# Forward pass of four hybrid layers: state-space, attention and expert blocks

A Trainium2 kernel in Tile, and a series of changes to it. Each change is traced through the code, then its result is given.

The kernel keeps the residual `c.x` and the transposed normalised tokens `c.xnT` on chip and runs four layers over four sequences of 512 tokens. Each layer is a set of Python generators that `weave` interleaves by their progress, and `c.step()` after every piece issues deferred transposes queued by `layernorm`. In `full_attention`, 64 head-and-sequence steps form `q` and `k`, after the first four with `SevenProducts` (seven block products instead of eight, accumulating in PSUM banks), then scores and softmax, transposes one step behind and values two steps behind. PSUM banks come from three tags, "mm" with four slots, "tr" and "acc" with two each. Data dependencies are ordered by the framework from the access history, and `keep_in_program_order` fixes the order of chosen instructions.

## The inputs

The reference program's inputs, by name, type and shape:

~~~text
L0_attn_hidden_states: float32 [4, 512, 256]
L0_attn_W_in: float32 [4384, 256]
L0_attn_conv_w: float32 [2304, 4]
L0_attn_conv_b: float32 [2304]
L0_attn_dt_bias: float32 [32]
L0_attn_A_log: float32 [32]
L0_attn_D_param: float32 [32]
L0_attn_norm_w: float32 [2048]
L0_attn_W_out: float32 [256, 2048]
L0_ffn_w_gate: float32 [1024, 256]
L0_ffn_w_up: float32 [1024, 256]
L0_ffn_w_down: float32 [256, 1024]
L1_attn_wq_a: float32 [256, 192]
L1_attn_q_a_ln_w: float32 [192]
L1_attn_wq_b: float32 [192, 3072]
L1_attn_wkv_a: float32 [256, 128]
L1_attn_kv_a_ln_w: float32 [64]
L1_attn_wkv_b: float32 [64, 4096]
L1_attn_wo: float32 [2048, 256]
L1_ffn_W_q: float32 [256, 128]
L1_ffn_keys: float32 [2, 64, 64]
L1_ffn_down_embed: float32 [512, 256]
L1_ffn_up_embed: float32 [512, 256]
L1_ffn_gate_w: float32 [256, 1024]
L1_ffn_up_w: float32 [256, 1024]
L1_ffn_down_w: float32 [1024, 256]
L2_attn_Wq: float32 [256, 256]
L2_attn_bq: float32 [256]
L2_attn_Wkv: float32 [32, 256]
L2_attn_bkv: float32 [32]
L2_ffn_gate_w: float32 [8, 256]
L2_ffn_wg: float32 [8, 256, 128]
L2_ffn_wu: float32 [8, 256, 128]
L2_ffn_wd: float32 [8, 128, 256]
L2_ffn_sg: float32 [256, 256]
L2_ffn_su: float32 [256, 256]
L2_ffn_sd: float32 [256, 256]
L3_attn_W_Q: float32 [16, 256, 128]
L3_attn_W_K: float32 [16, 256, 128]
L3_attn_W_V: float32 [16, 256, 128]
L3_attn_W_O: float32 [16, 128, 256]
L3_attn_b_Q: float32 [16, 128]
L3_attn_b_K: float32 [16, 128]
L3_attn_b_V: float32 [16, 128]
L3_attn_b_O: float32 [256]
L3_ffn_router_w: float32 [8, 256]
L3_ffn_gate_w: float32 [8, 512, 256]
L3_ffn_up_w: float32 [8, 512, 256]
L3_ffn_down_w: float32 [8, 256, 512]
~~~

## The kernel

This version passes the check below. Parts that the changes do not touch are left out, as marked.

~~~python
from contextlib import ExitStack
import numpy as np
import concourse.bass as bass
import concourse.tile as tile
from concourse import mybir
F32 = mybir.dt.float32
U32 = mybir.dt.uint32
I32 = mybir.dt.int32
AF = mybir.ActivationFunctionType
ALU = mybir.AluOpType
AX = mybir.AxisListType
P = 128
NB, SEQ, DM = 4, 512, 256
NT = NB * SEQ
NTILE = NT // P
TPB = SEQ // P
NEG = -1.0e30
C_ID, C_LE, C_GT, C_ONE, C_NEG, C_DUP, C_IOTA, C_LOW = (
    0, 128, 256, 384, 512, 640, 768, 832,
)
C_END = 896
class Ctx:
    def __init__(self, tc, stack):
# ... lines 24 to 26 left out
        pool = lambda name, **kw: stack.enter_context(tc.tile_pool(name=name, **kw))
# ... lines 28 to 31 left out
    def tile(self, pool, shape, tag, dtype=F32, **kw):
        self.n += 1
        return pool.tile(shape, dtype, tag=tag, name=f"{tag}_{self.n}", **kw)
    def ps(self, tag="mm"):
        return self.tile(self.psum, [P, 512], tag, bufs={"mm": 4, "tr": 2, "acc": 2}[tag])
    def unit(self, src):
        w = self.tile(self.weights, [P, 3072], "wu")
        self.nc.sync.dma_start(w[:, : src.shape[1]], src)
        return w
    def parts(self, n, then):
        self.users, self.then = dict.fromkeys(range(NB), n), then
    def part_done(self, b):
        self.users[b] -= 1
        if self.users[b] == 0:
            self.then(b)
    def step(self, all_of_it=False):
        for item in list(self.later):
            item[0] -= 1
            if all_of_it or item[0] <= 0:
                self.later.remove(item)
                item[1]()
    def settle(self, b):
        for item in list(self.later):
            if item[2] == b:
                self.later.remove(item)
                item[1]()
def v3(ap, b):
    return ap.rearrange("p (a b) -> p a b", b=b)
def rsqrt(c, pool, out, in_, scale):
    s = c.tile(pool, list(in_.shape), "rsq")
    c.nc.scalar.activation(s, in_, AF.Sqrt, bias=c.eps, scale=scale)
    c.nc.vector.reciprocal(out, s)
def layernorm(c, b, tokens=None):
    nc, pool = c.nc, c.ln
    c.eps = c.eps5
    mv = c.tile(pool, [P, TPB, 2], "mv")
    for t in range(TPB):
        st = c.tile(pool, [P, 6], "st", bufs=2)
        nc.vector.bn_stats(out=st, in_=c.x[:, b * TPB + t, :])
        nc.vector.bn_aggr(out=mv[:, t, :], in_=st)
    rstd = c.tile(pool, [P, TPB], "rstd")
    rsqrt(c, pool, rstd, mv[:, :, 1], 1.0)
    xns = []
    for t in range(TPB):
        xn = c.tile(pool, [P, DM], "xn", bufs=4)
# ... lines 77 to 93 left out
    c.later.append([8, turn, b])
def project(c, out, w, cols, tokens):
    for d in range(2):
        c.nc.tensor.matmul(
            out, lhsT=w[:, d, cols], rhs=c.xnT[:, d, tokens], start=(d == 0), stop=(d == 1)
        )
def project_tokens(c, out, w, cols, tokens):
    for d in range(2):
        c.nc.tensor.matmul(
            out, lhsT=c.xnT[:, d, tokens], rhs=w[:, d, cols], start=(d == 0), stop=(d == 1)
        )
def add_scaled(c, t, part, w=None):
    x = c.x[:, t, :]
    if w is None:
        return c.nc.vector.tensor_add(x, part, x)
    return c.nc.vector.scalar_tensor_tensor(x, part, w, x, ALU.mult, ALU.add)
def add_pair(c, t, parts):
    x = c.x[:, t : t + 2, :]
    c.nc.vector.tensor_add(x, parts, x)
def silu_times(c, pool, out, gate, other):
    sg = c.tile(pool, [P, SEQ], "sg", bufs=2)
    c.nc.scalar.activation(sg, gate, AF.Tanh, scale=0.5)
    c.nc.vector.scalar_tensor_tensor(sg, sg, 1.0, gate, ALU.add, ALU.mult)
    c.nc.vector.scalar_tensor_tensor(out, sg, 0.5, other, ALU.mult, ALU.mult)
# ... lines 118 to 120 left out
):
    nc = c.nc
    per = n // split
    for u, src in enumerate(srcs, first):
# ... lines 125 to 128 left out
        for b in seqs:
# ... lines 130 to 132 left out
            for k in range(n):
# ... lines 134 to 137 left out
                h = c.tile(pool, [P, SEQ], "hT", bufs=bufs)
# ... lines 139 to 141 left out
                else:
                    sg = c.tile(pool, [P, SEQ], "sg", bufs=2)
# ... lines 144 to 165 left out
HALF = SEQ // 2
# ... lines 167 to 181 left out
class Tokens:
    def __init__(self, c, pool):
        self.c = c
        self.sums = c.tile(pool, [P, 4, NB, HALF], "token_sums")
        self.ready = set()
# ... lines 187 to 201 left out
class SevenProducts:
    LEFT = (0, 1, 6, 2, 3, 4, 5)
    RIGHT = (0, 1, 2, 6, 3, 4, 5)
    def __init__(self, c, pool, left, right, out, shape, tags=("mm", "mm", "mm"), swap=False, bufs=6):
        self.c, self.pool, self.out, self.shape, self.tags = c, pool, out, shape, tags
        self.left, self.right, self.swap, self.bufs = left, right, swap, bufs
        self.n = int(np.prod(shape))
    def product(self, bank, k, first, last=False):
        l, r = self.left[self.LEFT[k - 1]], self.right[self.RIGHT[k - 1]]
        lhsT, rhs = (r, l) if self.swap else (l, r)
        self.c.tc.keep_in_program_order(
            self.c.nc.tensor.matmul(bank, lhsT=lhsT, rhs=rhs, start=first, stop=True, skip_group_check=not first,)
        )
    def bank(self, k):
        flat = self.c.ps(self.tags[k])[:, : self.n]
        return flat if len(self.shape) == 1 else v3(flat, self.shape[1])
    def copied(self, bank):
        r = self.c.tile(self.pool, [P, *self.shape], "part", bufs=self.bufs)
        self.c.nc.scalar.copy(r, bank)
        return r
    def p1(self):
        self.a = self.bank(0)
        self.product(self.a, 1, True)
        self.r1 = self.copied(self.a)
    def p5(self):
        self.b = self.bank(1)
        self.product(self.b, 5, True)
        self.r5 = self.copied(self.b)
    def p2(self):
        bank = self.bank(2)
        self.product(bank, 2, True, True)
        self.out(0, bank, self.r1)
    def p6(self):
        self.product(self.a, 6, False)
        self.r6 = self.copied(self.a)
    def p3(self):
        self.product(self.b, 3, False, True)
        self.out(1, self.b, self.r6)
    def p7(self):
        self.product(self.a, 7, False)
        self.out(3, self.a, self.r5)
    def p4(self):
        self.product(self.a, 4, False, True)
        self.out(2, self.a, None)
class SevenProductGlus:
    def __init__(self, c, sums, tokens, srcs, factor):
        self.c, self.sums, self.tokens, self.srcs, self.factor = c, sums, tokens, srcs, factor
        self.units = {}
    def load(self, u):
        c = self.c
        w = c.unit(self.srcs[u])
        wg, wu = v3(w[:, :1024], 512), v3(w[:, 1024:2048], 512)
        s = c.tile(self.sums, [P, 4, 512], "unit_sums", bufs=2)
        self.units[u] = left_sums(
            c, [s[:, k, :] for k in range(4)],
            [[wu[:, 0, :], wu[:, 1, :]], [wg[:, 0, :], wg[:, 1, :]]],
        ), v3(w[:, 2048:], DM)
    def start(self, u, p, k, hT):
        c, nc, pool = self.c, self.c.nc, self.pool
        ups = {}
        def hidden(half, gate):
            sg = c.tile(pool, [P, 2, HALF], "sg", bufs=2)
            nc.scalar.activation(sg, gate, AF.Silu)
            h = c.tile(pool, [P, SEQ], "hT", bufs=14)
            nc.vector.tensor_mul(v3(h, HALF), sg, ups[half])
            hT[half].append(h)
        def out(which, bank, part):
            if which == 2:
                return hidden(0, bank)
            y = c.tile(pool, [P, 2, HALF], "whole", bufs=5)
# ... lines 272 to 291 left out
    def pieces(self, pool):
        self.pool = pool
        n_units = len(self.srcs)
        order = [(u, p, k) for u in range(n_units) for p in range(NB // 2) for k in range(4)]
        last, jobs = None, []
        for n in range(len(order) + 6):
            now = None
            if n < len(order):
                u, p, k = order[n]
                if (p, k) == (1, 0) and u + 1 < n_units:
                    self.load(u + 1)
                if k == 0:
                    hT = [[], []]
                now = self.start(u, p, k, hT), u, p, k, hT
                now[0].p1()
                yield 0.87
            if last:
                last[0].p7()
                yield 0.87
            if now:
                now[0].p5()
                yield 0.87
                now[0].p2()
                yield 0.87
            if last:
                last[0].p4()
                yield 0.87
            for _ in range(2):
                if jobs:
                    self.down(*jobs.pop(0))
                    yield 1.74
            if now:
                now[0].p6()
                yield 0.87
                now[0].p3()
                yield 0.87
            if last and last[3] == 3:
                jobs += [(*last[1:3], half, j, last[4]) for half in range(2) for j in range(4)]
            last = now
def weave(c, *streams, flush=True):
    live = [[start * total, total, gen] for gen, total, start in streams]
    while live:
        s = min(live, key=lambda s: s[0] / s[1])
        cost = next(s[2], None)
        if cost is None:
            live.remove(s)
        else:
            s[0] += cost
        c.step()
    if flush:
        c.step(True)
def mamba_pieces(c, a, ws, open_pool):
    nc, tc = c.nc, c.tc
    HG, HD = 8, 64
# ... lines 346 to 354 left out
    dt = c.tile(keep, wide, "dt")
    after = c.tile(keep, wide, "after")
    etot = c.tile(keep, wide, "etot")
    eye = c.tile(keep, [P, HG, P], "eye")
    nc.gpsimd.tensor_copy(eye, c.ident[:, None, :].to_broadcast([P, HG, P]))
    own = c.tile(dram, [NTILE, 32, P], "own")
    since = c.tile(dram, [NTILE, 32, P], "since")
    def causal_conv(pool, src, k, out):
        y = c.tile(pool, [P, SEQ], "cy", bufs=2)
# ... lines 364 to 372 left out
    def time_steps():
        wide_tile = lambda tag: c.tile(pool, wide, tag)
# ... lines 375 to 384 left out
        expA = c.tile(keep, [P, 32], "expA")
# ... lines 386 to 404 left out
        for b in range(NB):
# ... lines 406 to 411 left out
            rows = c.tile(pool, [P, TPB, P], "sq")[:, :2, :]
# ... lines 413 to 425 left out
    def load_in(i):
        w_in[i] = c.tile(pg2, [P, 2048], "w_in")
        nc.sync.dma_start(w_in[i], a["m_units"][i % 4][:, :2048])
    def sequence(b):
        tokens = slice(b * SEQ, (b + 1) * SEQ)
        BT = c.tile(pb, [P, SEQ], "BT", bufs=1)
        CT = c.tile(pb, [P, SEQ], "CT")
# ... lines 433 to 443 left out
        Btok = c.tile(pb, [P, TPB, P], "Btok")
        CB = c.tile(pb, [P, TPB, P], "CB")
        nc.scalar.copy(Btok, v3(pt, P))
        nc.scalar.copy(CB, v3(pcb, P))
        acc = c.tile(pb, [P, TPB, DM], "acc")
        ssq = c.tile(pb, [P, TPB, 2, P], "ssq", bufs=1)
        seqs[b] = CT, Btok, CB, acc, ssq
        yield 1.3
    def group(i, k):
        b, g = i // 4, i % 4
        tokens = slice(b * SEQ, (b + 1) * SEQ)
        if k == 0:
            if i < 15:
                load_in(i + 1)
            wo = c.tile(pg2, [P, 4, DM], "wo")
# ... lines 459 to 461 left out
            groups[i] = (
                w_in.pop(i), wo, c.tile(pg2, [P, 4, SEQ], "xc"), c.tile(pg2, [P, 4, SEQ], "sg")
# ... lines 464 to 473 left out
    def decays(i, t):
        G = c.tile(pool, [P, HG, P], "G", bufs=3)
# ... lines 476 to 481 left out
    def products(n):
        flat = Gs[n // 4, n % 4].rearrange("p h t -> p (h t)")
        tc.keep_in_program_order(nc.vector.tensor_tensor_scan(
            flat, flat, eye.rearrange("p h t -> p (h t)"), 0.0, ALU.mult, ALU.add
        ))
    def before(i, t):
# ... lines 488 to 491 left out
        G = Gs.pop((i, t))
# ... lines 493 to 495 left out
        xdt = c.tile(pool, [P, 512], "xdt")
        nc.vector.tensor_mul(v3(xdt, HD), v3(pt, HD), by_head(dt[:, tt, hs]))
        eb = None
        xD = c.tile(pool, [P, 4, P], "xD")
        for k in range(4):
            nc.scalar.mul(xD[:, k, :], xc[:, k, cols], d_par[:, 4 * g + k : 4 * g + k + 1])
        if t > 0:
            eb = c.tile(pool, [P, 4, P], "eb")
# ... lines 504 to 509 left out
    def before_gpsimd(i, t):
# ... lines 511 to 517 left out
        if t < TPB - 1:
            chunk[2] = xw = c.tile(pool, [P, 512], "xw")
# ... lines 520 to 523 left out
    def within(i, t):
# ... lines 525 to 528 left out
        y = c.tile(pool, [P, 4, P], "y", bufs=3)
        if t > 0:
            S = state[i]
# ... lines 532 to 540 left out
        if t < TPB - 1:
            pst = c.ps()
            nc.tensor.matmul(pst, lhsT=Btok[:, t, :], rhs=xw, start=True, stop=True)
            if t == 0:
                S = state[i] = c.tile(pool, [P, 512], "S")
# ... lines 546 to 559 left out
        sq = c.tile(pool, [P, 4, P], "sq")
# ... lines 561 to 567 left out
    def project_out(i, t, y, sq):
# ... lines 569 to 576 left out
        if i == 15:
            if t == 0:
                sums.append(c.tile(pb, [P, TPB], "sums", bufs=1))
# ... lines 580 to 590 left out
        if g == 3 and t == TPB - 1:
# ... lines 592 to 601 left out
            rs = c.tile(pb, [P, TPB], "rs")
# ... lines 603 to 651 left out
def first_loads(c, a, x_in, con, ws, unit):
    nc = c.nc
    load = nc.sync.dma_start
    def tokens(lo, hi):
        load(
            c.x[:, lo:hi, :], x_in[lo * P : hi * P, :].rearrange("(t p) d -> p t d", p=P)
        )
    def chunks(k):
        part = lambda v: v[:, :2048].rearrange("p (m j) -> p m j", j=512)[:, :, k * P : (k + 2) * P]
        load(part(unit), part(a["g0_units"][0]))
    tokens(0, 2)
# ... lines 663 to 672 left out
def layer0(c, a, x_in, con):
    with ExitStack() as stack:
        open_pool = lambda name, bufs, **kw: stack.enter_context(
            c.tc.tile_pool(name=name, bufs=bufs, **kw)
        )
        c.weights = open_pool("m_w", 1)
        unit = c.tile(c.weights, [P, 3072], "wu")
        ws = c.tile(open_pool("m_ws", 1), [P, 762], "ws")
# ... lines 681 to 685 left out
        def glu_units():
            same = dict(bufs=5, out_tag="tr")
            yield from glu_pieces(c, glu, [unit], loaded=True, last=False, **same)
            yield from glu_pieces(c, glu, [a["g0_units"][1]], first=1, **same)
            yield from glu_pieces(
                c, glu, [a["g1_units"][0]], last=False, seqs=[0, 1], bufs=5, out_tag="mm"
            )
        c.parts(2, lambda b: layernorm(c, b, c.xn[b * SEQ : (b + 1) * SEQ, :]))
        weave(
            c,
# ... lines 696 to 698 left out
def late_mask(c, pool, sign=-1.0):
    late = c.tile(pool, [P, SEQ], "late")
    c.nc.vector.memset(late[:, : SEQ - P], 0.0)
    c.nc.vector.tensor_scalar_mul(late[:, SEQ - P :], c.neg, sign)
    return late
def exp_scores(c, pool, late, q, k, i, total, scale=1.0, kept=lambda ins: ins, **kw):
    nc = c.nc
    n = (i + 1) * P
    sc = c.ps()[:, :n]
    kept(nc.tensor.matmul(sc, lhsT=q[:, i * P : n], rhs=k[:, :n], start=True, stop=True))
    pr = c.tile(pool, [P, n], f"pr{i}", **kw)
    nm = c.tile(pool, [P, 1], "nm", bufs=4)
    nc.vector.tensor_tensor_reduce(
        out=pr, in0=sc, in1=late[:, SEQ - n :], scale=scale, scalar=-NEG,
        op0=ALU.add, op1=ALU.min, accum_out=nm,
    )
    nc.scalar.activation(pr, pr, AF.Exp, bias=nm, scale=-1.0, accum_out=total)
    return pr
def heads_out(c, zT, wo, b):
    for t in range(TPB):
# ... lines 719 to 725 left out
def latent_pieces(c, a, keep, open_pool):
    nc, tc = c.nc, c.tc
    QL, KL = 192, 64
    scale = 192.0 ** -0.5
    ws = c.unit(a["l_small"])
    wa = v3(ws[:, :768], 384)
    qa0 = c.tile(keep, [P, NT], "qa0")
    qa1 = c.tile(keep, [P, NT], "qa1")
    kf = c.tile(keep, [P, 2, NT], "kf")
    cv = c.tile(keep, [P, NTILE, KL], "cv")
    late = late_mask(c, keep)
    tab = c.tile(keep, [P, 2 * SEQ], "tab")
    nc.scalar.dma_start(tab, a["l_tab"])
    cosq, sinq = tab[:, :SEQ], tab[:, SEQ:]
    kv_w = c.tile(keep, [P, 1], "kv_w")
# ... lines 741 to 744 left out
    def carry(g):
# ... lines 746 to 760 left out
        wl0 = c.tile(pool, [P, 256], "wl0")
        wl1 = c.tile(pool, [P, 256], "wl1")
        wz = c.tile(pool, [P, 2, DM], "wz")
# ... lines 764 to 767 left out
    def queries(p):
# ... lines 769 to 772 left out
        tokens = slice(b * SEQ, (b + 1) * SEQ)
        cols = slice(pair * P, (pair + 1) * P)
        pe, pl = c.ps(), c.ps()
        nc.tensor.matmul(pe, lhsT=wpe0[:, cols], rhs=qa0[:, tokens], start=True, stop=False)
# ... lines 777 to 779 left out
        pes, psw = (c.tile(pool, [P, SEQ], n, bufs=1) for n in ("pes", "psw"))
# ... lines 781 to 783 left out
        qf = c.tile(pool, [P, 2, SEQ], "qf")
# ... lines 785 to 788 left out
    def rotate(pes, psw, qf):
        pec = c.tile(pool, [P, SEQ], "pec", bufs=1)
# ... lines 791 to 794 left out
    def probabilities(s, i):
        p, h = s // 2, s % 2
        b = p // 2 % 4
        if i == 0:
            totals[s] = c.tile(pool, [P, TPB], "total")
        rinv = totals[s]
        prs[s].append(exp_scores(
            c, pool, late, qfs[p][:, h, :], kf[:, h, b * SEQ : (b + 1) * SEQ], i, rinv[:, i : i + 1]
        ))
        if i >= TPB - 2:
            done = slice(0, i + 1) if i < TPB - 1 else slice(i, i + 1)
            nc.vector.reciprocal(rinv[:, done], rinv[:, done])
            for j in range(TPB)[done]:
                nc.scalar.mul(prs[s][j], prs[s][j], rinv[:, j : j + 1])
    def turned(s, j):
        pt = c.ps("tr")
        n = SEQ - j * P
        for i in range(j, TPB):
            nc.tensor.transpose(
                pt[:, (i - j) * P : (i - j + 1) * P], prs[s][i][:, j * P : (j + 1) * P], c.ident
            )
        copy = nc.scalar.copy if j % 2 else nc.vector.tensor_copy
        return lambda: copy(PTs[s][:, START[j] : START[j] + n], pt[:, :n])
    START = (0, 512, 896, 1152)
    qfs, prs, totals, PTs, zTs = {}, {}, {}, {}, {}
    rope = c.tile(pool, [P, SEQ], "psw", bufs=1)
    nc.scalar.dma_start(rope, a["l_rope"])
    lats = []
    def latents(b):
        if b < 2:
            rooms = [c.tile(pool, [P, 1280], "PT")[:, :1024]]
        elif b == 2:
            rooms = [c.tile(pool, [P, SEQ], "zT", bufs=3) for _ in range(2)]
        else:
            rooms = [c.tile(pool, [P, 2, SEQ], "qf").rearrange("p a b -> p (a b)")]
# ... lines 830 to 858 left out
    ms = v3(c.tile(pool, [P, 256], "wl0")[:, : 2 * NTILE], NTILE)
    for b in range(NB):
        tokens = slice(b * SEQ, (b + 1) * SEQ)
        lats.append(latents(b))
        for t in range(TPB):
# ... lines 864 to 868 left out
            sq = c.tile(pool, [P, QL + KL], "pr1")
# ... lines 870 to 880 left out
        rot = c.tile(pool, [P, SEQ], "pr3")
# ... lines 882 to 885 left out
    rs = v3(c.tile(pool, [P, 256], "wl1")[:, : 2 * NTILE], NTILE)
# ... lines 887 to 904 left out
    for s in range(65):
        if s < 64:
            prs[s] = []
        for i in range(TPB):
            if s < 64:
                probabilities(s, i)
            if s > 0:
                if i == 0:
                    PTs[s - 1] = c.tile(pool, [P, 1280], "PT")
# ... lines 914 to 941 left out
        zTs[pair] = c.tile(pool, [P, SEQ], "zT", bufs=3)
# ... lines 943 to 958 left out
def product_key_pieces(c, a, keep, pool, dram, xn):
    nc, tc = c.nc, c.tc
    NP, K, NK, NE = NTILE // 2, 8, 64, 512
    w = c.tile(keep, [P, 512], "pw")
    nc.sync.dma_start(w, a["p_unit"])
    wq, keys = v3(w[:, :256], P), v3(w[:, 256:], P)
    routed = c.tile(dram, [NP, 2 * P, 2, K], "routed")
    ids = c.tile(keep, [P, NTILE, K], "ids", U32)
    sm = c.tile(keep, [P, NTILE, K], "sm")
    for T in range(NP):
# ... lines 969 to 972 left out
        qT = c.tile(pool, [P, 256], "qT")
# ... lines 974 to 980 left out
        route = c.tile(pool, [P, 4, NK], "route")
        nc.scalar.copy(route, v3(pr, NK))
        yield 0.3
        mv = c.tile(pool, [P, 4, K], "mv")
        mi = c.tile(pool, [P, 4, K], "mi", U32)
# ... lines 986 to 990 left out
        mif = c.tile(pool, [P, 4, K], "mif")
# ... lines 992 to 994 left out
        sums = c.tile(pool, pairs, "sums")
        pair_id = c.tile(pool, pairs, "pair_id")
# ... lines 997 to 1003 left out
        top = c.tile(pool, [P, 2, K], "top")
        pk = c.tile(pool, [P, 2, K], "pk", U32)
# ... lines 1006 to 1009 left out
        pkf = c.tile(pool, [P, 2, K], "pkf")
        nc.vector.tensor_copy(pkf, pk)
        yield 1.0
        both = c.tile(pool, [P, 2, 2, K], "both")
        for half in range(2):
            hit = c.tile(pool, [P, K, NK], "hit")
# ... lines 1016 to 1028 left out
        tot = c.tile(pool, [P, 2], "tot")
# ... lines 1030 to 1034 left out
        turned = c.tile(pool, [P, 2, 2, K], "turned")
# ... lines 1036 to 1039 left out
    def gather(t, k):
        if k == 0:
            tok[t] = c.tile(pool, [P, DM], "tok", bufs=2)
            nc.sync.dma_start(tok[t], xn[t * P : (t + 1) * P, :])
        e = c.tile(pool, [P, 2 * DM], "e", bufs=8)
# ... lines 1045 to 1049 left out
    def dot_product(t, k):
        if k == 0:
            dots[t] = c.tile(pool, [P, K], "dot", bufs=2)
        prod = c.tile(pool, [P, DM], "prod")
        tc.keep_in_program_order(nc.vector.tensor_tensor_reduce(
            out=prod, in0=rows[t, k][:, :DM], in1=tok[t], scale=1.0, scalar=0.0,
            op0=ALU.mult, op1=ALU.add, accum_out=dots[t][:, k : k + 1],
        ))
# ... lines 1058 to 1060 left out
    for t in range(NTILE):
# ... lines 1062 to 1064 left out
        act = c.tile(pool, [P, K], "act")
        nc.scalar.activation(act, dots[t], AF.Tanh, scale=0.5)
        nc.vector.scalar_tensor_tensor(act, act, 1.0, dots[t], ALU.add, ALU.mult)
        nc.vector.tensor_mul(act, act, sm[:, t, :])
        yield 0.5
        for k in range(K):
            add_scaled(c, t, rows[t, k][:, DM:], act[:, k : k + 1])
            if k == K - 1 and t % TPB == TPB - 1:
                c.part_done(t // TPB)
            yield 0.5
            if t + 1 < NTILE:
                gather(t + 1, k)
def layer1(c, a, xn, following):
    with ExitStack() as stack, ExitStack() as right:
        def pool_of(name, bufs, stack=stack, **kw):
            return stack.enter_context(c.tc.tile_pool(name=name, bufs=bufs, **kw))
# ... lines 1081 to 1083 left out
        keep = pool_of("l_keep", 1)
        latent = latent_pieces(c, a, keep, lambda: pool_of("l_h", 2))
        def glu_units():
            same = dict(tanh=True, bufs=5)
            yield from glu_pieces(c, glu, [a["g1_units"][0]], last=False, seqs=[2, 3], **same)
            yield from glu_pieces(c, glu, [a["g1_units"][1]], first=1, **same)
        def room():
            right.close()
            following.first()
            yield 1.0
            yield from following.routing(0)
        weave(
            c,
            (latent, 457.0, 0.0),
            (product_key_pieces(c, a, p_keep, p_t, dram, xn), 237.0, 0.02),
            (glu_units(), 126.0, 0.0),
            (room(), 270.0, 0.915),
            flush=False,
        )
def full_attention(c, a, sums, tokens):
    nc, tc = c.nc, c.tc
    scale = 128.0 ** -0.5
    with ExitStack() as stack:
        keep, pool = (
            stack.enter_context(tc.tile_pool(name=name, bufs=bufs, side="right"))
            for name, bufs in (("f_keep", 1), ("f_h", 2))
        )
        bias = c.tile(keep, [P, 48 + DM], "bias")
        nc.sync.dma_start(bias, a["f_small"])
        late = late_mask(c, keep, 1.0)
        units = {}
        def load(g):
            w = c.unit(a["f_units"][g])
            wq, wk, wv = (v3(w[:, i * 1024 : (i + 1) * 1024], 512) for i in range(3))
            wo = c.tile(pool, [P, 4, DM], "wo")
            nc.sync.dma_start(wo, v3(a["f_out"][g], DM))
            s = c.tile(sums, [P, 4, 512], "unit_sums", bufs=2)
            qk = left_sums(
                c, [s[:, k, :] for k in range(4)],
                [[wq[:, 0, :], wq[:, 1, :]], [wk[:, 0, :], wk[:, 1, :]]],
            )
            units[g] = [qk, wv, None, wo, w]
        def value_sums(g):
            wv = units[g][1]
            s = c.tile(pool, [P, 4, DM], "value_sums", bufs=1)
            units[g][2] = left_sums(
                c, [s[:, k, :] for k in range(4)],
                [[wv[:, d, half * DM : (half + 1) * DM] for d in range(2)] for half in range(2)],
            )
        def projections(n):
            g, b, h = n // 16, n // 4 % 4, n % 4
            hh = 4 * g + h
            q, k = c.tile(pool, [P, SEQ], "q"), c.tile(pool, [P, SEQ], "k")
            def out(which, bank, part):
                to = (q, k)[which // 2][:, which % 2 * HALF : (which % 2 + 1) * HALF]
                col = which // 2 * 16 + hh
                shift = bias[:, col : col + 1]
                if part is None:
                    nc.scalar.activation(to, bank, AF.Identity, bias=shift)
                else:
                    nc.vector.scalar_tensor_tensor(to, bank, shift, part, ALU.add, ALU.add)
            left = [v[:, h * P : (h + 1) * P] for v in units[g][0]]
            right = [v[:, 0, :] for v in tokens.right(b)]
            return q, k, SevenProducts(c, pool, left, right, out, (HALF,))
        def plain_projections(h):
            wq, wk = (v3(units[0][4][:, i * 1024 : (i + 1) * 1024], 512) for i in range(2))
            q, k = c.tile(pool, [P, SEQ], "q"), c.tile(pool, [P, SEQ], "k")
            cols = slice(h * P, (h + 1) * P)
            def keys():
                pk = c.ps()
                project(c, pk, wk, cols, slice(0, SEQ))
                nc.scalar.activation(k, pk, AF.Identity, bias=bias[:, 16 + h : 17 + h])
            def queries():
                pq = c.ps()
                project(c, pq, wq, cols, slice(0, SEQ))
                nc.vector.tensor_scalar_add(q, pq, bias[:, h : h + 1])
            return q, k, (keys, queries)
        def plain_values():
            V = c.tile(pool, [P, TPB, 4, P], "V")
# ... lines 1163 to 1168 left out
        def values_of(g, b):
            V = c.tile(pool, [P, TPB, 4, P], "V")
            right = tokens.right(b)
            def group(t):
                def out(which, bank, part):
                    col = which // 2 * 2
                    to = V[:, which % 2 * 2 + t, col : col + 2, :].rearrange("p h d -> p (h d)")
                    if part is None:
                        nc.scalar.copy(to, bank)
                    else:
                        nc.vector.tensor_add(to, bank, part)
                return SevenProducts(
                    c, pool, units[g][2], [v[:, 0, t * P : (t + 1) * P] for v in right], out,
                    (DM,), ("mm", "mm", "acc"), swap=True,
                )
            groups = [group(t) for t in range(2)]
            return V, groups
        def probabilities(q, k, i):
            rinv = c.tile(pool, [P, 1], "rinv", bufs=4)
            pr = exp_scores(c, pool, late, q, k, i, rinv, -scale, tc.keep_in_program_order)
            nc.vector.reciprocal(rinv, rinv)
            nc.vector.tensor_scalar_mul(pr, pr, rinv)
            return pr
        def turned(head, i):
            if head is None:
                return
            if i == TPB - 1:
                head["PT"] = c.tile(pool, [P, TPB, SEQ], "PT")
            PT, pr, n = head["PT"], head["prs"][i], (i + 1) * P
            pt = c.ps("tr")
            for j in range(i + 1):
                cols = slice(j * P, (j + 1) * P)
                tc.keep_in_program_order(nc.tensor.transpose(pt[:, cols], pr[:, cols], c.ident))
            nc.vector.tensor_copy(PT[:, : i + 1, i * P : n], v3(pt[:, :n], P))
        def values(head):
            h, zT = head["h"], head["zT"]
            z = c.ps("acc")
            for j in range(TPB):
                tc.keep_in_program_order(nc.tensor.matmul(
                    z[:, j * P :], lhsT=head["V"][:, j, h, :], rhs=head["PT"][:, j, j * P :],
                    start=(j == 0), stop=(j == TPB - 1),
                ))
            hh = head["hh"]
            nc.scalar.activation(zT[:, h, :], z, AF.Identity, bias=bias[:, 32 + hh : 33 + hh])
            yield 2.1
            if h == 3:
                heads_out(c, zT, head["wo"], head["b"])
                if hh == 15:
                    c.part_done(head["b"])
                yield 6.8
        load(0)
        value_sums(0)
        second = last = None
        for n in range(64):
            g, b, h = n // 16, n // 4 % 4, n % 4
            hh = 4 * g + h
            plain = n < 4
            tail = []
            late_group = None if plain else ahead[2]
            if h == 0 and late_group:
                late_group.p4()
                late_group = None
                yield 0.45
            if h == 0:
                for t in range(b * TPB, (b + 1) * TPB):
                    if g == 2:
                        nc.gpsimd.tensor_add(c.x[:, t, :], c.x[:, t, :], bias[:, 48:])
                if plain:
                    c.settle(b)
                    for V in plain_values():
                        if isinstance(V, float):
                            yield V
                else:
                    V, tail = values_of(g, b)
                    for k_ in ("p1", "p5", "p2", "p6", "p3", "p7"):
                        for group in tail:
                            getattr(group, k_)()
                            yield 0.45
                zT = c.tile(pool, [P, 4, SEQ], "zT", bufs=1)
                if b == 3 and g < 3:
                    load(g + 1)
            if (h, b) == (1, 3) and g < 3:
                value_sums(g + 1)
            if plain:
                q, k, both = plain_projections(h)
                for one in both:
                    one()
                    yield 1.7
            else:
                q, k, _ = ahead
            head = dict(h=h, hh=hh, b=b, V=V, zT=zT, wo=units[g][3], prs=[])
            now = None
            if 3 <= n < 63:
                ahead = projections(n + 1)
                now = ahead[2]
            if tail:
                turned(last, 3)
                yield 0.45
                for group in tail:
                    group.p4()
                    yield 0.45
            if now:
                now.p1()
                yield 0.45
            if second:
                yield from values(second)
            if late_group:
                late_group.p4()
                yield 0.45
            if now:
                now.p5()
                yield 0.45
            if not tail:
                turned(last, 3)
                yield 0.45
            if now:
                now.p2()
                yield 0.45
                now.p6()
                yield 0.45
            for i in range(TPB):
                head["prs"].append(probabilities(q, k, i))
                if i < 3:
                    turned(last, 2 - i)
                yield 0.7
                if now and i < 2:
                    (now.p3, now.p7)[i]()
                    yield 0.45
            second, last = last, head
        turned(last, 3)
        yield from values(second)
        for i in range(3):
            turned(last, 2 - i)
        yield from values(last)
def head_mix(c, pool, w, bs):
    nc = c.nc
    H, HD, W = 16, 16, 288
    wqkv = v3(w[:, : 2 * W], W)
    bias = w[:, 2 * W : 3 * W]
    n = len(bs) * TPB
    full = [P, TPB, H, HD]
    heads = lambda v: v.rearrange("p t (h d) -> p t h d", d=HD)
    qkv = c.tile(pool, [P, n, W], "qkv")
    s = c.tile(pool, [P, n, H], "s")
    parts = [slice(i * TPB, (i + 1) * TPB) for i in range(len(bs))]
    for b, part in zip(bs, parts):
        c.settle(b)
        for t in range(TPB):
            tt = b * TPB + t
            pq = c.ps()[:, :W]
            project_tokens(c, pq, wqkv, slice(0, W), slice(tt * P, (tt + 1) * P))
            nc.vector.tensor_add(qkv[:, part.start + t, :], pq, bias)
            yield 0.5
        prod = c.tile(pool, full, "prod")
# ... lines 1323 to 1327 left out
    top = c.tile(pool, [P, n, H], "top")
    nc.vector.tensor_copy(top, s)
    nc.vector.tensor_sub(s, s, top)
    nc.scalar.activation(s, s, AF.Exp, scale=HD ** -0.5)
    yield 1.0
    nc.vector.reciprocal(top, s)
    nc.vector.tensor_mul(s, s, top)
    for b, part in zip(bs, parts):
        prod = c.tile(pool, full, "prod")
# ... lines 1337 to 1343 left out
        yield 0.5
def softmax(c, s, m, scale):
    nc = c.nc
    wide = list(s.shape)
# ... lines 1348 to 1353 left out
def router(c, pool, wr, bs, p=None, room=None):
    nc = c.nc
    E, n = 8, len(bs) * TPB
    pl = c.ps()[:, : n * E]
    for i, b in enumerate(bs):
        c.settle(b)
        for t in range(TPB):
            tt, to = b * TPB + t, (i * TPB + t) * E
            project_tokens(
                c, pl[:, to : to + E], wr, slice(0, E), slice(tt * P, (tt + 1) * P)
            )
    yield 2.0
    if p is None:
        p = c.tile(pool, [P, TPB, E], "p")
    nc.vector.tensor_copy(p, v3(pl, E))
    m = c.tile(pool, [P, n], "m")
    softmax(c, p, m, 1.0)
    yield 2.0
    full = [P, n, E, E]
    other, own = p[:, :, None, :].to_broadcast(full), p[:, :, :, None].to_broadcast(full)
    if room is None:
        before, tie = c.tile(pool, full, "before"), c.tile(pool, full, "tie")
    else:
        before, tie = (
            v.rearrange("p (t e f) -> p t e f", e=E, f=E) for v in (room[:, :512], room[:, 512:1024])
        )
    nc.vector.tensor_tensor(before, other, own, ALU.is_gt)
    nc.vector.tensor_tensor(tie, other, own, ALU.is_equal)
    low = v3(c.low, E)[:, None, :, :].to_broadcast(full)
    nc.vector.tensor_mul(tie, tie, low)
    nc.vector.tensor_add(before, before, tie)
    return p, m, before, other
E8, HT, NS = 8, NTILE // 2, 23
PAIRS = [[t for t in (2 * j, 2 * j + 1) if t < NS] for j in range((NS + 1) // 2)]
EW = 6 * P
class Half:
    def __init__(self, c, k, pool, keep, dram, hf, xn):
        self.c, self.k, self.pool, self.hf, self.xn = c, k, pool, hf, xn
        self.xs = {}
        self.out = c.tile(dram, [NS * P, DM], "slots_out")
        new = lambda shape, tag, dtype=F32: c.tile(keep, shape, tag, dtype, bufs=2)
# ... lines 1395 to 1398 left out
    def dispatch(self):
        c, k, pool, nc = self.c, self.k, self.pool, self.c.nc
        room = c.tile(c.weights, [P, 3072], "wu")
        ends_at = [2048]
        def tile(shape, tag):
            if tag not in ("sel", "cum", "pick", "hit"):
                return c.tile(pool, shape, tag)
            n = int(np.prod(shape[1:]))
            flat = room[:, ends_at[0] : ends_at[0] + n]
            ends_at[0] += n
            if len(shape) == 3:
                return v3(flat, shape[2])
            return flat.rearrange("p (a b c) -> p a b c", b=shape[2], c=shape[3])
# ... lines 1412 to 1419 left out
        Z = 4
# ... lines 1421 to 1528 left out
    def gather(self, pool):
        for j, pair in enumerate(PAIRS):
            x = self.xs[j] = self.c.tile(pool, [P, 2, DM], "xs", bufs=20)
# ... lines 1532 to 1537 left out
    def experts(self, weights, pool, opool):
# ... lines 1539 to 1541 left out
        def turn(j):
# ... lines 1543 to 1550 left out
            xsT[j] = c.tile(pool, [P, 4, P], "xsT", bufs=2)
            nc.scalar.copy(xsT[j][:, : 2 * n, :], v3(pt[:, : 2 * n * P], P))
        def hidden(j):
# ... lines 1554 to 1562 left out
            sg = c.tile(pool, [P, 2, P], "gate", bufs=2)
            hs[j] = c.tile(pool, [P, 2, P], "hs", bufs=2)
            nc.scalar.activation(sg[:, :n, :], ph[:, :n, :P], AF.Silu)
            nc.vector.tensor_mul(hs[j][:, :n, :], sg[:, :n, :], ph[:, :n, P:])
        def turn_hidden(j):
# ... lines 1568 to 1571 left out
            hT[j] = c.tile(pool, [P, 2, P], "hsT", bufs=2)
            nc.scalar.copy(hT[j][:, :n, :], v3(pt[:, : n * P], P))
        def down(j):
# ... lines 1575 to 1581 left out
            os = c.tile(opool, [P, 2, DM], "os", bufs=2)
# ... lines 1583 to 1586 left out
        N = len(pairs)
# ... lines 1588 to 1607 left out
    def combine(self, pool):
        c, nc = self.c, self.c.nc
        for t in range(HT):
            tt = self.hf * HT + t
            for r in range(2):
                row = c.tile(pool, [P, DM], "row", bufs=6)
                nc.gpsimd.indirect_dma_start(
                    out=row, out_offset=None, in_=self.out,
                    in_offset=bass.IndirectOffsetOnAxis(
                        ap=self.slot[:, r * HT + t : r * HT + t + 1], axis=0
                    ),
                )
                c.tc.keep_in_program_order(
                    add_scaled(c, tt, row, self.weight[:, r, t : t + 1])
                )
            if tt % TPB == TPB - 1:
                c.part_done(tt // TPB)
            yield 1.0
class Layer2:
    def __init__(self, c, a, xns):
        self.c, self.a, self.xns = c, a, xns
        self.stack = ExitStack()
    def pool(self, name, stack=None, **kw):
        kw = {"bufs": 1, "side": "right", **kw}
        return (stack or self.stack).enter_context(self.c.tc.tile_pool(name=name, **kw))
    def first(self):
# ... lines 1634 to 1638 left out
        small = c.tile(keep, [P, 152], "t_small")
        c.nc.gpsimd.dma_start(small, a["t_small"])
        self.weights = c.tile(route, [P, E8 * EW], "weights")
        c.nc.gpsimd.dma_start(self.weights, a["t_experts"])
        k = dict(router=v3(small[:, :16], 8), iota=small[:, 16:144], token=small[:, 144:])
        self.halves = [Half(c, k, route, keep, dram, hf, self.xns[hf]) for hf in range(2)]
    def run(self):
        c, a = self.c, self.a
        self.rows = self.pool("t_rows", side="left")
        with self.early, ExitStack() as stack:
            xs, temp, mixer = (self.pool(name, stack) for name in ("t_xs", "t_temp", "h_t"))
            unit = c.unit(a["t_shared"])
            h_small = c.tile(mixer, [P, 864], "h_small")
            c.nc.sync.dma_start(h_small, a["h_unit"])
            first, last = self.halves
            def mix():
                for hf in range(2):
                    yield from head_mix(c, mixer, h_small, [2 * hf, 2 * hf + 1])
            def second():
                yield from self.routing(1)
                yield from last.gather(xs)
            shared = glu_pieces(c, mixer, [unit], n=2, width=256, loaded=True, bufs=4)
            experts = [half.experts(self.weights, temp, self.rows) for half in self.halves]
            weave(
                c, (shared, 44.0, 0.0), (first.gather(xs), 24.0, 0.0), (second(), 38.0, 0.08),
                (experts[0], 45.0, 0.1), (mix(), 15.0, 0.0), flush=False,
            )
            weave(c, (experts[1], 40.0, 0.0), (first.combine(self.rows), 11.0, 0.15), flush=False)
    def routing(self, hf):
        return self.halves[hf].dispatch()
    def rest(self):
        yield from self.halves[1].combine(self.rows)
        self.stack.close()
def top_p_weights(c, wr, pool, cws):
    nc = c.nc
    for b in range(NB):
        p, _, before, other = yield from router(c, pool, v3(wr, 8), [b])
        nc.vector.tensor_mul(before, before, other)
        cw = cws[:, b * TPB : (b + 1) * TPB, :]
        nc.vector.tensor_reduce(cw, before, AX.X, ALU.add)
        nc.vector.scalar_tensor_tensor(
            cw, cw, float(np.float32(0.9)), p, ALU.is_le, ALU.mult
        )
        yield 1.0
def layer3(c, a, ahead, store):
    with ExitStack() as stack:
        pool = lambda name, **kw: stack.enter_context(c.tc.tile_pool(name=name, bufs=1, **kw))
        sums = pool("o_s", side="right")
        tokens = Tokens(c, sums)
        cws = c.tile(sums, [P, NTILE, 8], "cw")
        wr = c.tile(sums, [P, 16], "wr")
        c.nc.sync.dma_start(wr, a["o_router"])
        glus = SevenProductGlus(
            c, sums, tokens, [a["o_units"][e] for e in range(8)],
            lambda e, t: cws[:, t, e : e + 1],
        )
        def attention():
            yield from full_attention(c, a, sums, tokens)
        def rest():
            yield from ahead
            c.parts(2, store)
        def prepared():
            glus.load(0)
            yield 1.0
            with c.tc.tile_pool(name="o_r", bufs=1) as room:
                yield from top_p_weights(c, wr, room, cws)
        weave(
            c, (rest(), 110.0, 0.012), (attention(), 765.0, 0.0), (prepared(), 200.0, 0.87),
# ... lines 1707 to 1709 left out
def program(tc, a, x_in, out):
    nc = tc.nc
    with ExitStack() as stack:
        c = Ctx(tc, stack)
        c.x = c.tile(c.keep, [P, NTILE, DM], "x")
        c.xnT = c.tile(c.keep, [P, 2, NT], "xnT")
        con = c.tile(c.keep, [P, C_END], "con")
        c.ident, c.le, c.gt, c.ones, c.neg, c.dup = (
            con[:, k : k + P] for k in (C_ID, C_LE, C_GT, C_ONE, C_NEG, C_DUP)
        )
        c.ident_le = con[:, C_ID : C_ID + 2 * P]
        c.iota, c.low = con[:, C_IOTA : C_IOTA + 64], con[:, C_LOW : C_LOW + 64]
        eps = c.tile(c.keep, [P, 2], "eps")
# ... lines 1723 to 1725 left out
        dram = stack.enter_context(tc.tile_pool(name="dram", bufs=1, space=bass.MemoryType.DRAM))
        c.xn = c.tile(dram, [NT, DM], "xn_tokens")
        layer0(c, a, x_in, con)
        c.weights = stack.enter_context(tc.tile_pool(name="weights", bufs=3))
        halves = [c.tile(dram, [NT // 2, DM], "xn_half") for _ in range(2)]
        c.parts(3, lambda b: layernorm(c, b, halves[b // 2][b % 2 * SEQ : (b % 2 + 1) * SEQ, :]))
        second = Layer2(c, a, halves)
        layer1(c, a, c.xn, second)
        c.parts(3, lambda b: layernorm(c, b))
        c.pinned = True
        second.run()
        def store(b):
            for t in range(b * TPB, (b + 1) * TPB):
                nc.sync.dma_start(out[t * P : (t + 1) * P, :], c.x[:, t, :])
        layer3(c, a, second.rest(), store)
def rows(w):
    k = w.shape[0] // P
    return w.reshape(k, P, -1).transpose(1, 0, 2).reshape(P, -1)
def spread(v):
    return np.broadcast_to(v.reshape(1, -1), (P, v.size))
def padded(w):
    return np.concatenate([w, np.zeros((P - w.shape[0], w.shape[1]), w.dtype)]) if w.shape[0] < P else w
def rope_tables():
    inv = np.float32(1.0) / np.float32(10000.0) ** (np.arange(0, 64, 2, dtype=np.float32) / np.float32(64))
    ang = (np.arange(SEQ, dtype=np.float32)[:, None] * inv[None, :]).astype(np.float64).T
    return np.cos(ang), np.sin(ang)
def constants():
# ... lines 1753 to 1757 left out
    con[:, C_ONE : C_ONE + P] = 1.0
    con[:, C_NEG : C_NEG + P] = np.where(j <= i, 0.0, NEG)
    con[:, C_DUP : C_DUP + P] = i % 64 == j % 64
    con[:, C_IOTA : C_IOTA + 64] = np.arange(64)
    con[:, C_LOW : C_LOW + 64] = (np.arange(8)[None, :] < np.arange(8)[:, None]).reshape(1, 64)
    return con
def glu_units(gate, up, down):
    return np.stack([
        np.concatenate([rows(gate[:, s]), rows(up[:, s]), rows(down[s])], axis=1)
        for s in (slice(k, k + 512) for k in range(0, gate.shape[1], 512))
    ])
def lay_out(i):
# ... lines 1770 to 1794 left out
    a["l_tab"] = np.concatenate(
        [np.tile(t, (2, 1)) * -(192.0 ** -0.5) for t in (np.r_[cos, cos], np.r_[-sin, sin])], axis=1
# ... lines 1797 to 1853 left out
def kernel(**inputs):
# ... lines 1855 to 1860 left out
    a = {
        k: nc.dram_tensor(f"in_{k}", v.shape, mybir.dt.from_np(v.dtype), kind="ExternalInput").ap()
        for k, v in arrays.items()
    }
    out = nc.dram_tensor("out", (NT, DM), F32, kind="ExternalOutput").ap()
# ... lines 1866 to 1870 left out
~~~

## The check

Each version is built for the chip and then run in the instruction-level simulator with its race detector on. The run must end, and the outputs must be finite and agree with the reference within bounds. A version can fail by a data race (a PSUM bank conflict among them), a semaphore race, a deadlock, NaN or inf, wrong values, a read of memory that it has not written, or a refusal by the build. The simulator fills memory that was never written with NaN and refuses most reads of bytes that still belong to an earlier tile. Tile gives a tile its slot at its first write; tiles of one tag take their slots in the order in which the code first writes them, while other ready work may be reordered; a deadlock over slots is found when the kernel is built.

## Change 1, to the kernel above

This one passes the check and is taken as given; a later change starts from it.

~~~diff
--- before.py
+++ after.py
@@ -701,11 +701,11 @@
     c.nc.vector.memset(late[:, : SEQ - P], 0.0)
     c.nc.vector.tensor_scalar_mul(late[:, SEQ - P :], c.neg, sign)
     return late
-def exp_scores(c, pool, late, q, k, i, total, scale=1.0, kept=lambda ins: ins, **kw):
+def exp_scores(c, pool, late, q, k, i, total, scale=1.0, **kw):
     nc = c.nc
     n = (i + 1) * P
     sc = c.ps()[:, :n]
-    kept(nc.tensor.matmul(sc, lhsT=q[:, i * P : n], rhs=k[:, :n], start=True, stop=True))
+    nc.tensor.matmul(sc, lhsT=q[:, i * P : n], rhs=k[:, :n], start=True, stop=True)
     pr = c.tile(pool, [P, n], f"pr{i}", **kw)
     nm = c.tile(pool, [P, 1], "nm", bufs=4)
     nc.vector.tensor_tensor_reduce(
@@ -1185,7 +1185,7 @@
             return V, groups
         def probabilities(q, k, i):
             rinv = c.tile(pool, [P, 1], "rinv", bufs=4)
-            pr = exp_scores(c, pool, late, q, k, i, rinv, -scale, tc.keep_in_program_order)
+            pr = exp_scores(c, pool, late, q, k, i, rinv, -scale)
             nc.vector.reciprocal(rinv, rinv)
             nc.vector.tensor_scalar_mul(pr, pr, rinv)
             return pr
@@ -1198,16 +1198,16 @@
             pt = c.ps("tr")
             for j in range(i + 1):
                 cols = slice(j * P, (j + 1) * P)
-                tc.keep_in_program_order(nc.tensor.transpose(pt[:, cols], pr[:, cols], c.ident))
+                nc.tensor.transpose(pt[:, cols], pr[:, cols], c.ident)
             nc.vector.tensor_copy(PT[:, : i + 1, i * P : n], v3(pt[:, :n], P))
         def values(head):
             h, zT = head["h"], head["zT"]
             z = c.ps("acc")
             for j in range(TPB):
-                tc.keep_in_program_order(nc.tensor.matmul(
+                nc.tensor.matmul(
                     z[:, j * P :], lhsT=head["V"][:, j, h, :], rhs=head["PT"][:, j, j * P :],
                     start=(j == 0), stop=(j == TPB - 1),
-                ))
+                )
             hh = head["hh"]
             nc.scalar.activation(zT[:, h, :], z, AF.Identity, bias=bias[:, 32 + hh : 33 + hh])
             yield 2.1
@@ -1218,6 +1218,10 @@
                 yield 6.8
         load(0)
         value_sums(0)
+        ahead = projections(0)
+        for k in ("p1", "p5", "p2", "p6", "p3", "p7", "p4"):
+            getattr(ahead[2], k)()
+            yield 0.5
         second = last = None
         for n in range(64):
             g, b, h = n // 16, n // 4 % 4, n % 4
@@ -1257,35 +1261,23 @@
             else:
                 q, k, _ = ahead
             head = dict(h=h, hh=hh, b=b, V=V, zT=zT, wo=units[g][3], prs=[])
-            now = None
-            if 3 <= n < 63:
-                ahead = projections(n + 1)
-                now = ahead[2]
-            if tail:
-                turned(last, 3)
-                yield 0.45
-                for group in tail:
-                    group.p4()
-                    yield 0.45
-            if now:
-                now.p1()
+            turned(last, 3)
+            yield 0.45
+            for group in tail:
+                group.p4()
                 yield 0.45
             if second:
                 yield from values(second)
             if late_group:
                 late_group.p4()
                 yield 0.45
-            if now:
-                now.p5()
-                yield 0.45
-            if not tail:
-                turned(last, 3)
-                yield 0.45
-            if now:
-                now.p2()
-                yield 0.45
-                now.p6()
-                yield 0.45
+            now = None
+            if 3 <= n < 63:
+                ahead = projections(n + 1)
+                now = ahead[2]
+                for k_ in ("p1", "p5", "p2", "p6"):
+                    getattr(now, k_)()
+                    yield 0.45
             for i in range(TPB):
                 head["prs"].append(probabilities(q, k, i))
                 if i < 3:
~~~

## Change 2, on top of change 1

~~~diff
--- before.py
+++ after.py
@@ -1218,10 +1218,6 @@
                 yield 6.8
         load(0)
         value_sums(0)
-        ahead = projections(0)
-        for k in ("p1", "p5", "p2", "p6", "p3", "p7", "p4"):
-            getattr(ahead[2], k)()
-            yield 0.5
         second = last = None
         for n in range(64):
             g, b, h = n // 16, n // 4 % 4, n % 4
~~~

The change deletes the `projections(0)` call and its seven product steps that ran before the head loop. Two things are to be checked: whether `ahead` is bound to the projections of the current head wherever the loop reads it, and whether `tokens.right(b)` still forms each sequence's sums from a finished `c.xnT` at its new first call.

`ahead` is bound by `ahead = projections(n + 1)` under `if 3 <= n < 63` and read in `late_group = None if plain else ahead[2]` and `q, k, _ = ahead`. Both reads are skipped while `plain = n < 4`, so the first comes at n = 4 and meets what n = 3 bound, and n = 63 meets what n = 62 bound. Heads 0 to 3 take `q` and `k` from `plain_projections(h)`, so the deleted group's tiles had no reader.

Sequence 0's first `tokens.right` call moves to `projections(16)` at n = 15, after `c.settle(b)` at n = 0 has issued any deferred `turn`. Sequence 1's stays in `projections(4)`: `run` has already finished `first.combine`, and at least 26 yields, each followed by `c.step()`, precede the call, against a countdown of 8.

`rest()` reaches t = 3 and t = 7 at 4.32/110 and 8.32/110, which is about 30 and 58 on attention's 765. `projections(8)` and `projections(12)` follow printed costs of about 75 and 122, with more than eight yields between. Each call finds its part of `c.xnT` written.

Verdict: it passes the check.

Result: the version passed the check.

## Change 3, to the kernel above

~~~diff
--- before.py
+++ after.py
@@ -1669,8 +1669,11 @@
     def rest(self):
         yield from self.halves[1].combine(self.rows)
         self.stack.close()
-def top_p_weights(c, wr, pool, cws):
+def top_p_weights(c, a, pool, cws):
     nc = c.nc
+    wr = c.tile(pool, [P, 16], "wr")
+    nc.sync.dma_start(wr, a["o_router"])
+    yield 0.1
     for b in range(NB):
         p, _, before, other = yield from router(c, pool, v3(wr, 8), [b])
         nc.vector.tensor_mul(before, before, other)
@@ -1686,8 +1689,6 @@
         sums = pool("o_s", side="right")
         tokens = Tokens(c, sums)
         cws = c.tile(sums, [P, NTILE, 8], "cw")
-        wr = c.tile(sums, [P, 16], "wr")
-        c.nc.sync.dma_start(wr, a["o_router"])
         glus = SevenProductGlus(
             c, sums, tokens, [a["o_units"][e] for e in range(8)],
             lambda e, t: cws[:, t, e : e + 1],
@@ -1699,11 +1700,10 @@
             c.parts(2, store)
         def prepared():
             glus.load(0)
-            yield 1.0
             with c.tc.tile_pool(name="o_r", bufs=1) as room:
-                yield from top_p_weights(c, wr, room, cws)
+                yield from top_p_weights(c, a, room, cws)
         weave(
-            c, (rest(), 110.0, 0.012), (attention(), 765.0, 0.0), (prepared(), 200.0, 0.87),
+            c, (rest(), 110.0, 0.012), (attention(), 765.0, 0.0), (prepared(), 25.0, 0.96),
             flush=False,
         )
         weave(c, (glus.pieces(pool("o_t")), 1.0, 0.0))
~~~

The change moves `wr` and its load from pool `o_s` into `top_p_weights` and pool `o_r`, and starts `prepared()` at 0.96 with total 25.0. Two things are to be checked: whether `wr` holds the loaded `o_router` in bytes free of earlier tiles throughout all four `router` calls, and whether `router`'s "mm" bank is released without blocking attention's pinned products at the new position.

`wr` is the only tile of its tag in `o_r`. Its DMA writes all 16 columns, and `v3(wr, 8)` with `slice(0, E)` reads exactly those 16. The load stands before every matmul in the code, so the recorded dependency orders them, and its first write takes bytes only after earlier tiles have released them. The `with` block spans all four `router` calls, and `o_t` opens after the weave has ended. While both pools are open, `o_s` has lost what `o_r` gained.

`prepared()` begins at 24.0/25 = 0.96. After `yield 0.1` it stands at 0.964 and writes `pl`; `yield 2.0` takes it to 26.1/25 = 1.044. Attention's last pieces therefore lie in the code between the eight matmuls and `nc.vector.tensor_copy(p, v3(pl, E))`, and any pinned matmul among them that draws a new "mm" bank finds one slot fewer.

Neither those matmuls nor the copy is pinned. The copy needs `pl` and the "p" slot, which is fresh for the first router and later freed by the previous sequence's Vector work. It can run while a pinned matmul waits, and the bank returns.

Verdict: it passes the check.

Result: the version passed the check.

## Change 4, on top of change 2

~~~diff
--- before.py
+++ after.py
@@ -1255,7 +1255,7 @@
                     one()
                     yield 1.7
             else:
-                q, k, _ = ahead
+                q, k, late_group = ahead
             head = dict(h=h, hh=hh, b=b, V=V, zT=zT, wo=units[g][3], prs=[])
             turned(last, 3)
             yield 0.45
~~~

The change binds the third element of `ahead` to `late_group` instead of `_` when a non-plain head takes its `q` and `k`. Two things are to be checked: whether `p4` is issued exactly once for each `SevenProducts` from `projections`, heads with `h == 0` included, and whether `k` holds its final values when `probabilities(q, k, i)` reads it.

For a head with `h == 0` and n >= 4, the early block calls `late_group.p4()` and sets `late_group = None`. The new line then binds `late_group` to the same group again, so `if late_group:` after `values(second)` issues a second `p4`. Heads with other `h` issue one.

That second call lengthens the life of `self.a`. At n = 4 the bank of `projections(4)` stays held through `values_of(0, 1)`, whose groups draw `a` and `b` from "mm". The pending bank is 1; both `p1` calls make 3; group 0's `p5` makes 4. Group 1's `p5` needs a fifth of four slots. The pending bank waits for the second `p4`, the two group `a` banks for the tail's `p4`, and group 0's `b` for `p3`. All of these are held behind group 1's `p5`, by `keep_in_program_order` in `product` together with the first-write order of the "acc" banks and the order of writes to one bank, and that `p5` waits for one of their banks. The circle is closed.

`k` is written before `probabilities` in code order, but the repeated `p4` would add product 4 twice into `k[:, :HALF]`. The deadlock is met first, because it is found while building.

Verdict: it deadlocks.

Result: the version deadlocked.

~~~text
DeadlockException: Deadlock detected!
Tile wu_5468_18515 (needed by I-18516, InstDMACopy from kernel.py::39) is waiting for a slot of tag 'wu' of pool 'weights' (bufs=3); all of that tag's slots are held by wu_3909_13954, wu_4356_15267, wu_4912_16885.
Tile wo_4913_16887 (needed by I-16888, InstDMACopy from kernel.py::1119) is waiting for a slot of tag 'wo' of pool 'f_h' (bufs=2); all of that tag's slots are held by wo_3910_13956, wo_4357_15269.
Tile value_sums_4389_15363 (needed by I-15364, InstTensorTensor from kernel.py::177) is waiting for a slot of tag 'value_sums' of pool 'f_h' (bufs=1); all of that tag's slots are held by value_sums_3912_13963.
[cut]
~~~

## Change 5, to the kernel above

~~~diff
--- before.py
+++ after.py
@@ -1198,16 +1198,16 @@
             pt = c.ps("tr")
             for j in range(i + 1):
                 cols = slice(j * P, (j + 1) * P)
-                tc.keep_in_program_order(nc.tensor.transpose(pt[:, cols], pr[:, cols], c.ident))
+                nc.tensor.transpose(pt[:, cols], pr[:, cols], c.ident)
             nc.vector.tensor_copy(PT[:, : i + 1, i * P : n], v3(pt[:, :n], P))
         def values(head):
             h, zT = head["h"], head["zT"]
             z = c.ps("acc")
             for j in range(TPB):
-                tc.keep_in_program_order(nc.tensor.matmul(
+                nc.tensor.matmul(
                     z[:, j * P :], lhsT=head["V"][:, j, h, :], rhs=head["PT"][:, j, j * P :],
                     start=(j == 0), stop=(j == TPB - 1),
-                ))
+                )
             hh = head["hh"]
             nc.scalar.activation(zT[:, h, :], z, AF.Identity, bias=bias[:, 32 + hh : 33 + hh])
             yield 2.1
~~~

The change removes `keep_in_program_order` from the transposes in `turned` and the matmuls in `values`, leaving the score and `SevenProducts` matmuls pinned. Two things are to be checked: whether the matmuls into `z` still execute with the `start` one first and the rest accumulating, and whether the "tr" and "acc" slots are freed in an order that lets the pinned matmuls proceed.

`z = c.ps("acc")` is `[P, 512]`, one whole bank. The matmul for j writes `z[:, j * P :]`, so j = 0 covers all 512 columns and every later one overlaps it and its predecessors. The write-after-write record keeps them in code order without a pin, and the Trainium skill ("TensorE: Matmul & The Clock Gate") states that matmuls start and complete in program order. The `start` one is first, no other group shares the bank, and the activation reads the whole of `z` after the last. The transposes fill disjoint 128-column strips and accumulate nothing.

The code order is unchanged. `pt` is copied out inside its own `turned` call, and `z` is read before `yield 2.1`, so these calls leave no "tr" or "acc" bank waiting for later code. `PT` has two slots: head m first writes in iteration m + 1, and head m - 2 is last read by `values` in iteration m. `pr{i}` of head n waits for head n - 2, whose transposes stand in iteration n - 1.

Each pinned score or product thus waits only for earlier work, which waits for no later pinned matmul. No circle forms.

Verdict: it passes the check.

Result: the version passed the check.

## Change 6, on top of change 2

~~~diff
--- before.py
+++ after.py
@@ -1218,17 +1218,12 @@
                 yield 6.8
         load(0)
         value_sums(0)
-        second = last = None
+        second = last = late_group = None
         for n in range(64):
             g, b, h = n // 16, n // 4 % 4, n % 4
             hh = 4 * g + h
             plain = n < 4
             tail = []
-            late_group = None if plain else ahead[2]
-            if h == 0 and late_group:
-                late_group.p4()
-                late_group = None
-                yield 0.45
             if h == 0:
                 for t in range(b * TPB, (b + 1) * TPB):
                     if g == 2:
@@ -1255,7 +1250,7 @@
                     one()
                     yield 1.7
             else:
-                q, k, _ = ahead
+                q, k, late_group = ahead
             head = dict(h=h, hh=hh, b=b, V=V, zT=zT, wo=units[g][3], prs=[])
             turned(last, 3)
             yield 0.45
~~~

The change removes the early `p4` call for heads with `h == 0` and takes `late_group` from `ahead`, so every pending `p4` follows `values(second)`. Two things are to be checked: whether the "mm" slots suffice for the pending `self.a` together with the banks of both `values_of` groups, and whether `p4` completes `k` before `probabilities` reads it.

At n = 3 `projections(4)` issues `p1`, `p5`, `p2`, `p6`, `p3` and `p7`; its `self.a` still waits for `p4`. At n = 4, `h == 0`, the code now goes straight to `values_of(0, 1)`, and `late_group.p4()` stands only after `values(second)`.

The two groups use tags `("mm", "mm", "acc")`, and the loop runs each step for both groups. With the pending `self.a` one "mm" slot is held; the two `p1` calls make three; group 0's `p5` makes four. Group 1's `p5` asks for a fifth, and "mm" has four. The pending bank is released by `late_group.p4()`, the groups' `a` banks by the tail's `p4`, group 0's `b` by its `p3`. All four releases need products that are held behind group 1's `p5`, by `keep_in_program_order` in `product` together with the first-write order of the "acc" banks and the order of writes to one bank, and that product cannot start without a bank. No member of this circle can move.

The second place holds in code order: `p4` writes `k[:, :HALF]` through `out(2, self.a, None)` before the `probabilities` loop reads `k`. The build stops at the fifth bank all the same.

Verdict: it deadlocks.

Result: the version deadlocked.

~~~text
DeadlockException: Deadlock detected!
Tile wu_5468_18493 (needed by I-18494, InstDMACopy from kernel.py::39) is waiting for a slot of tag 'wu' of pool 'weights' (bufs=3); all of that tag's slots are held by wu_3909_13954, wu_4356_15261, wu_4912_16871.
Tile wo_4913_16873 (needed by I-16874, InstDMACopy from kernel.py::1119) is waiting for a slot of tag 'wo' of pool 'f_h' (bufs=2); all of that tag's slots are held by wo_3910_13956, wo_4357_15263.
Tile value_sums_4389_15357 (needed by I-15358, InstTensorTensor from kernel.py::177) is waiting for a slot of tag 'value_sums' of pool 'f_h' (bufs=1); all of that tag's slots are held by value_sums_3912_13963.
[cut]
~~~

## Change 7, on top of change 2

~~~diff
--- before.py
+++ after.py
@@ -709,7 +709,7 @@
     pr = c.tile(pool, [P, n], f"pr{i}", **kw)
     nm = c.tile(pool, [P, 1], "nm", bufs=4)
     nc.vector.tensor_tensor_reduce(
-        out=pr, in0=sc, in1=late[:, SEQ - n :], scale=scale, scalar=-NEG,
+        out=pr, in0=sc, in1=late[:, SEQ - n :], scale=1.0, scalar=-NEG,
         op0=ALU.add, op1=ALU.min, accum_out=nm,
     )
     nc.scalar.activation(pr, pr, AF.Exp, bias=nm, scale=-1.0, accum_out=total)
@@ -1110,7 +1110,8 @@
         )
         bias = c.tile(keep, [P, 48 + DM], "bias")
         nc.sync.dma_start(bias, a["f_small"])
-        late = late_mask(c, keep, 1.0)
+        nc.gpsimd.tensor_scalar_mul(bias[:, :16], bias[:, :16], -scale)
+        late = late_mask(c, keep)
         units = {}
         def load(g):
             w = c.unit(a["f_units"][g])
~~~

The change fixes the reduce scale in `exp_scores` at 1.0, multiplies `bias[:, :16]` by `-scale`, and builds full attention's `late` with the default sign. Two things are to be checked: whether both the weight and bias parts of `q` carry the factor `-scale` into `sc`, and whether the sign of `late` suits `ALU.min` and the `Exp` scale for each caller.

`q` has two parts. The weight part comes from `project(c, pq, wq, ...)` in the plain heads and from the `SevenProducts` banks elsewhere; after it come only a plain copy, `tensor_scalar_add`, or `ALU.add` with `ALU.add`. No line there multiplies by `-scale`. The version it starts from applied the factor once, in the reduce, so the stored weights do not hold it, and the diff touches no weight. Only `bias[:, :16]` gains it, and the `-scale` passed by `probabilities` is now read by nothing.

Hence `sc` is (Wx)·k - scale·(b·k). `Exp` with `scale=-1.0` and `bias=nm` takes exp(min - sc): the weight part enters with factor -1 where +128 ** -0.5, about +0.088, is due. Its sign is turned and it is 11 times too large, so the softmax favours the smallest products.

The mask is right: the default sign makes masked entries +1e30, `ALU.min` passes over them and `Exp` gives 0. The latent caller already used 1.0 and that sign. The attention weights, and so the output, are wrong.

Verdict: it gives wrong values.

Result: the version gave wrong values.

~~~text
output 0 (4, 512, 256): relative error 1.485e+00 (under 2e-2 is asked for); farthest at (3, 248, 187): -12.28279972076416 for 1.2354801893234253
~~~

## Change 8, on top of change 2

~~~diff
--- before.py
+++ after.py
@@ -1218,17 +1218,12 @@
                 yield 6.8
         load(0)
         value_sums(0)
-        second = last = None
+        second = last = late_group = None
         for n in range(64):
             g, b, h = n // 16, n // 4 % 4, n % 4
             hh = 4 * g + h
             plain = n < 4
             tail = []
-            late_group = None if plain else ahead[2]
-            if h == 0 and late_group:
-                late_group.p4()
-                late_group = None
-                yield 0.45
             if h == 0:
                 for t in range(b * TPB, (b + 1) * TPB):
                     if g == 2:
~~~

The change initialises `late_group` to None before the head loop and removes both its assignment from `ahead[2]` and the `p4` call at `h == 0`. Two things are to be checked: whether every `SevenProducts` from `projections` has its `p4` issued before `probabilities` reads `k`, and whether the "mm" slot of `self.a` is freed in time for the `values_of` groups.

`late_group` is now assigned only in `second = last = late_group = None`; head steps still read `q, k, _ = ahead`. `if late_group:` is therefore never true, and no `SevenProducts` from `projections` issues `p4`.

In `projections`, `out` sends which = 0 and 1 to the halves of `q`, 3 to `k[:, HALF:]` and 2 to `k[:, :HALF]`. `p7` gives 3 and `p4` gives 2. The tile `k` of `projections(4)` takes its slot at `p7`'s write, columns 256 to 511; columns 0 to 255 are never written. Tag "k" has two slots and heads 0 to 3 have used four tiles, so this fifth one lies on an earlier head's `k`. At n = 4, i = 0, `exp_scores` reads `rhs=k[:, :n]` with n = 128, wholly inside the unwritten half. The simulator refuses those bytes as the earlier tile's; a chip would multiply by an earlier head's keys.

The banks are no obstacle: `self.a` is last read by `p7`'s `out`, so it is free before `values_of`, whose two groups take `a`, `a`, `b`, `b`, four of four. The build ends and the run breaks at the score matmul.

Verdict: it reads memory that it has not written, or goes out of bounds.

Result: the version read memory that it had not written, or went out of bounds.

~~~text
RuntimeError: Attempt to read data for sbuf tensor k_4017_14257 (id: 2503) accessed memory that's potentially conflicting with
  - k_3969_14118 (line 34, 
~~~
